# A change to a kernel

A Trainium2 kernel in raw Bass. Each change is traced through the code before it is run; then its result is given, and at the end why.

## The inputs

From the reference program:

~~~python
kernel_name = 'mk_adj_ffn_d2_adj_r2_13e86f'
~~~

The reference program's inputs, by name, type and shape:

~~~text
x: float32 [128, 128, 128]
adj: int32 [128, 128]
L0_gnn_W: float32 [128, 128]
L0_gnn_a: float32 [256, 1]
L0_ffn_gamma: float32 [128]
L0_ffn_beta: float32 [128]
L0_ffn_Wr: float32 [128, 8]
L0_ffn_br: float32 [8]
L0_ffn_W1: float32 [8, 128, 256]
L0_ffn_b1: float32 [8, 256]
L0_ffn_W2: float32 [8, 256, 128]
L0_ffn_b2: float32 [8, 128]
L1_gnn_W: float32 [128, 128]
L1_gnn_a: float32 [256, 1]
L1_ffn_router_w: float32 [32, 128]
L1_ffn_router_b: float32 [32]
L1_ffn_W1: float32 [32, 128, 32]
L1_ffn_b1: float32 [32, 32]
L1_ffn_W2: float32 [32, 32, 128]
L1_ffn_b2: float32 [32, 128]
~~~

## The kernel

This version passes the check below. Parts that the changes do not touch are left out, as marked.

~~~python
from contextlib import ExitStack
import concourse.bass as bass
from concourse import mybir
F32 = mybir.dt.float32
BF16 = mybir.dt.bfloat16
I32 = mybir.dt.int32
U32 = mybir.dt.uint32
ALU = mybir.AluOpType
ACT = mybir.ActivationFunctionType
AX = mybir.AxisListType
P = 128
NGRAPH = 128
G = 4
T = G * P
NG = NGRAPH // G
NTOK = NGRAPH * P
E0, H0 = 8, 256
E1, H1 = 32, 32
EPS = 1e-5
SLOPE = (0.2, 0.01)
MASKED = -(2.0 ** 100)
REGION = NTOK + 2 * P
# ... lines 23 to 28 stand in the diff
RA = ROW
NOWHERE = 1 << 20
EW = H0 + 2
PW = 2 * EW
VW = H1 + 1 + P
XW = P + 1
TWOS = [(t, 2) for t in range(0, NTILE[0] - 1, 2)] + [(t, 1) for t in range(NTILE[0] // 2 * 2, NTILE[0])]
OF_TILE = [(j, t - a) for j, (a, k) in enumerate(TWOS) for t in range(a, a + k)]
NX, NS, ND = 7, 10, 4
APART = 6
def first_of_two(n):
    return 0 if n % NS < (n - APART) % NS else 1
BATCH = [[(2 * b, 2) for b in range(NG // 2)] for l in range(2)]
ORDER = [(l * NG + g, k) for l in range(2) for g, k in BATCH[l]]
OF_GROUP = {g + d: b for b, (g, k) in enumerate(ORDER) for d in range(k)}
LAST = {g + k - 1: b for b, (g, k) in enumerate(ORDER)}
def parts(b):
    g, k = ORDER[b]
    i = g % NG + k - 1 + 6
    if k < 4:
        return i, i, i, i + 1
    return (i, i + 1, i + 2, i + 3) if i < NG - 1 else (i, i + 1, i + 1, i + 2)
PART = [[{parts(b)[p]: b for b in range(len(ORDER)) if ORDER[b][0] // NG == l} for p in range(4)] for l in range(2)]
RB = 4 * G
LOGITS = (T - G * E0, T - G * E1)
def program(nc, x, adj, W_0, a_0, gamma, beta, Wr, br, W1_0, b1_0, W2_0, b2_0,
            W_1, a_1, rw, rb, W1_1, b1_1, W2_1, b2_1, out):
    with ExitStack() as ctx:
        def sb(name, shape, dt=F32):
            return ctx.enter_context(nc.sbuf_tensor(name, shape, dt))
        sems = {}
        def sem(name):
            if name not in sems:
                sems[name] = ctx.enter_context(nc.semaphore(name))
            return sems[name]
        def after(eng, name, n, per=1, k=None):
            if n >= 0:
                eng.wait_ge(sem(name), per * n + (per if k is None else k))
# ... lines 67 to 69 left out
        xs0 = nc.dram_tensor("xs0", [DUMMY[0] + P, ROW], F32, kind="Internal").ap()
        xs1 = nc.dram_tensor("xs1", [DUMMY[1] + P, ROW], F32, kind="Internal").ap()
        xs = (xs0, xs1)
# ... lines 73 to 81 left out
        eps = sb("eps", [P, 2, 2 * G])
# ... lines 83 to 85 left out
        neghalf = sb("neghalf", [P, 2 * G])
# ... lines 87 to 107 left out
        vt = sb("vt", [P, E1, VW])
# ... lines 109 to 165 left out
        cum = [sb(f"cum{s}", [P, 2 * E1]) for s in range(2)]
        ge = sb("ge", [P, 2, E1])
        gc = sb("gc", [P, 2, E1])
        bk = sb("bk", [P, 2])
        start = sb("start", [P, 2])
        off = sb("off", [P, 2])
        ohb = sb("ohb", [P, 2, E1])
        rb_ = sb("rb_", [P, E1])
        rbs = sb("rbs", [P, 2])
        sgs = sb("sgs", [P, 2])
        ta = sb("ta", [P, 2])
        tb = sb("tb", [P, 2])
        tc = sb("tc", [P, 2])
        td = sb("td", [P, 2])
        fillf = sb("fillf", [P, E1])
        filli = [sb(f"filli{l}", [P, E1], I32) for l in range(2)]
        tabf = [sb(f"tabf{l}", [P, 4, 2]) for l in range(2)]
        tab = [sb(f"tab{l}", [8, P], I32) for l in range(2)]
        hqT = [sb(f"hqT{s}", [H1 + 1, T]) for s in range(2)]
        with ExitStack() as early:
            def raw(name, shape, dt=F32):
                return early.enter_context(nc.sbuf_tensor(name, shape, dt))
            adj_i = raw("adj_i", [P, P], I32)
            adj_f = raw("adj_f", [P, P])
            arow = raw("arow", [P, 2, 2, P])
            wprod = raw("wprod", [P, 2, 2, P])
            w1raw = raw("w1raw", [P, E0 * H0])
# ... lines 193 to 199 stand in the diff
            xi = [fm(f"xi{s}", [P, ROW]) for s in range(NXI)]
            wt = [fm(f"wt{s}", [P, PW]) for s in range(NW)]
            xn = [fm(f"xn{s}", [P, P]) for s in range(2)]
            xnT = [fm(f"xnT{s}", [P, P]) for s in range(2)]
            hT = [fm(f"hT{s}", [P, 4, P]) for s in range(2)]
            xr = [fm(f"xr{s}", [P, P]) for s in range(3)]
            ya = [fm(f"ya{s}", [P, P]) for s in range(2)]
            ob = fm("ob", [P, NO, XW])
            st2 = [fm(f"st2_{s}", [P, 6]) for s in range(2)]
            mv2 = [fm(f"mv2_{s}", [P, 2, 2]) for s in range(2)]
            ve2 = fm("ve2", [P, 2])
# ... lines 211 to 221 stand in the diff
            return nc.values_load_multi_w_load_instructions(
                ap, engines=[engine], min_val=0, max_val=top,
                skip_runtime_bounds_check_because="the table is made from counts of rows")[1]
        def column(engine, l, k, t, top):
            n = min(8, NTILE[l] - t)
# ... lines 227 to 233 stand in the diff
        @block.sync
        def _(sp):
            def const(name, dst_, src):
                sp.dma_start(dst_, src).then_inc(sem(name), 16)
            def load(n):
                l, g = divmod(n, NG)
                after(sp, "x1", n - NX)
                sp.dma_start(xb[n % NX][:, :, 0:(P, XW)[l]], xg[l][g]).then_inc(sem(f"x_in{n % NX}"), 16)
            def fills(l, half):
                sp.wait_ge(sem("fill_row"), l + 1)
                for r in numbers(mybir.EngineType.SP, filli[l][0:1, 16 * half:min(16 * half + 16, NB[l])], DUMMY[l] - P):
                    sp.dma_start(xs[l][bass.ds(r, P), :], pad[:, :]).then_inc(sem(f"filled{l}"), 16)
            def scattered(l):
                for s in range(NS):
                    uses = sum(1 for n in range((l + 1) * NG) if n % NS == s)
                    sp.wait_ge(sem(f"scattered{s}"), 16 * G * uses)
                sp.wait_ge(sem(f"filled{l}"), 16 * (NB[l] + 1))
            load(0)
            const("graph_in", wraw[0][:, 0:P], W_0)
            const("graph_in", wraw[1][:, 0:P], W_1)
            for l, a in enumerate((a_0, a_1)):
                const("graph_in", arow[:, l, :, :], a.rearrange("(o k f) u -> o k (f u)", o=1, k=2).broadcast_to([P, 2, P]))
            const("adj_in", adj_i[:, :], adj)
            load(1)
            const("route_in", gcol[:, :], gamma.rearrange("(p u) -> p u", u=1))
            const("route_in", bcol[:, :], beta.rearrange("(p u) -> p u", u=1))
            const("route_in", wr_sb[:, :], Wr)
# ... lines 261 to 269 left out
                      W2_0[:, c * P:(c + 1) * P, :].rearrange("e p d -> p e d"))
            const("b2_in", b2raw[:, :], b2_0.rearrange("(u e) d -> u (e d)", u=1).broadcast_to([P, E0 * P]))
            const("v_in", v1raw[:, :].rearrange("p (e h) -> p e h", e=E1), W1_1.rearrange("e d h -> d e h"))
            sp.wait_ge(sem("vt_zero"), 1)
            const("v2_in", vt[0:H1, :, H1 + 1:VW], W2_1.rearrange("e h d -> h e d"))
            const("v2_in", vt[H1:H1 + 1, :, H1 + 1:VW], b2_1.rearrange("(u e) d -> u e d", u=1))
            sp.dma_start(vt[0:H1, :, H1], b1_1.rearrange("e h -> h e"), allow_slow_non_contiguous=True).then_inc(sem("v2_in"), 16)
            sp.wait_ge(sem("pad"), 2)
            for l in range(2):
                sp.dma_start(xs[l][DUMMY[l]:DUMMY[l] + P, :], pad[:, :]).then_inc(sem(f"filled{l}"), 16)
            pairs = [(a, b) for a in range(E0) for b in range(a + 1, E0)]
            for n in range(NX, NG):
                load(n)
                if n == NX + 1:
                    sp.wait_ge(sem("w1c"), 1)
                    sp.wait_ge(sem("spare"), 4)
                for k in range(max(2 * (n - NX - 1), 0), min(2 * (n - NX - 1) + 2, len(pairs))):
                    for h in range(2):
                        sp.dma_start(wpd[k * P:(k + 1) * P, h * EW:(h + 1) * EW],
                                     w1c[:, pairs[k][h], :]).then_inc(sem("wpd"), 16)
            fills(0, 0)
            scattered(0)
            sp.wait_ge(sem("wpd"), 16 * 2 * len(pairs))
            sp.wait_ge(sem("table"), 1)
            for t in range(NTILE[0]):
                if t >= NXI:
                    sp.wait_ge(*rows_out(t - NXI))
# ... lines 297 to 306 stand in the diff
            fills(1, 0)
            scattered(1)
            sp.wait_ge(sem("table"), 2)
            for t in range(NTILE[1]):
                j, q = divmod(t, 4)
                if q == 0 and j >= NXQ:
# ... lines 313 to 319 stand in the diff
        @block.gpsimd
        def _(pool):
            pool.memset(ident[:, :], 0.0).then_inc(sem("zeroed"), 1)
            pool.wait_ge(sem("zeroed"), 1)
            pool.affine_select(out=ident[:, :], in_=ident[:, :], compare_op=ALU.not_equal, fill=1.0, base=0,
                               pattern=[[-1, P]], channel_multiplier=1).then_inc(sem("ident"), 1)
            pool.memset(neghalf[:, :], -0.5)
            for h in range(2):
                pool.memset(eps[:, h, h * G:(h + 1) * G], EPS)
                pool.memset(eps[:, h, (1 - h) * G:(2 - h) * G], EPS * EPS / (1.0 + EPS))
            pool.memset(eps1[:, :], EPS).then_inc(sem("eps"), 1)
            def spreads(l, i):
                n = l * NG + i
                enters, leaves = l == 0 and i + 1 < NG, i >= 5
                h = first_of_two(n + 1)
                after(pool, "moments", n + 1)
                if enters:
                    after(pool, "xn_g", n + 1 - NS)
                if leaves:
                    m = n - 5
                    s = m % NS
                    if m >= NS:
                        pool.wait_ge(sem(f"scattered{s}"), 16 * G * (m // NS))
                after(pool, "rstd", n)
                own = slice(0, 2 * G) if enters and leaves else slice(h * G, (h + 1) * G) if enters else slice((1 - h) * G, (2 - h) * G)
                e = eps[:, h, own] if l == 0 else eps1[:, :]
                v = var[:, own] if l == 0 else mv[:, :, 1]
                pool.tensor_tensor(ve[:, own], v, e, ALU.add).then_inc(sem("var_eps"), 1)
                after(pool, "var_eps", n + 1)
                if enters and leaves:
                    low, high = sorted([(n + 1) % NS, s])
                    column_ = [RA, RS] if low != s else [RS, RA]
                    (whole, half, row) = staged[:, low:high + 1:high - low, :, RS].ap
                    lower = staged[:, low, :, column_[0]]
                    to = bass.AP(tensor=lower.tensor, offset=lower.offset,
                                 ap=[list(whole), [half[0] + column_[1] - column_[0], 2], list(row)])
                    pool.tensor_tensor(to, ve[:, :].rearrange("p (h g) -> p h g", h=2),
                                       neghalf[:, :].rearrange("p (h g) -> p h g", h=2), ALU.pow).then_inc(sem("rstd"), 1)
                else:
                    to = stag[(n + 1) % NS][:, :, RA] if enters else stag[s][:, :, RS]
                    pool.tensor_tensor(to, ve[:, own], neghalf[:, own], ALU.pow).then_inc(sem("rstd"), 1)
# ... lines 361 to 363 left out
            pool.wait_ge(sem("eps"), 1)
# ... lines 365 to 367 left out
            for k, (a, b) in enumerate((a, b) for a in range(E0) for b in range(a + 1, E0)):
# ... lines 369 to 377 left out
                               pattern=[[1, P]], channel_multiplier=-1)
            pool.wait_ge(sem("pad"), 1)
            pool.memset(pad[:, ID:ID + 1].bitcast(I32), NOWHERE).then_inc(sem("pad"), 1)
            pool.memset(vt[:, :, :], 0.0).then_inc(sem("vt_zero"), 1)
            def scatter(n, half):
                l, g = divmod(n, NG)
                s, b = n % NS, OF_GROUP[n]
                after(pool, "dst", b)
                after(pool, "ids", n)
                for q in (2 * half, 2 * half + 1):
                    c = (n - ORDER[b][0]) * G + q
                    pool.indirect_dma_start(out=xs[l], out_offset=bass.IndirectOffsetOnAxis(ap=dst[b % ND][:, c:c + 1], axis=0),
                                            in_=stag[s][:, q, 0:ROW], in_offset=None).then_inc(sem(f"scattered{s}"), 16)
            def graph_layer(l):
                leave = {}
                step = 0
                for g, k in BATCH[l]:
                    for d in range(k):
                        step = max(step + 1, parts(OF_GROUP[l * NG + g])[3])
                        leave[step] = g + d
                for i in range(max(leave) + 1):
                    if (0, 5)[l] <= i < NG + 5:
                        spreads(l, i)
                    if l == 0 and i == 3:
                        pool.wait_ge(sem("b2_in"), 16)
                        pool.tensor_scalar(b2s[:, :], b2raw[:, :], -1.0, None, ALU.add).then_inc(sem("b2_less"), 1)
                    if i in leave:
# ... lines 405 to 421 stand in the diff
                for q in range(4):
                    pool.indirect_dma_start(out=orow, out_offset=bass.IndirectOffsetOnAxis(
                        ap=xq[j % NXQ][:, q, ID:ID + 1].bitcast(U32), axis=0),
                        in_=oq[j % NOQ][:, q, :], in_offset=None, bounds_check=NTOK - 1,
                        oob_is_err=False).then_inc(sem(f"stored{j % NOQ}"), 16)
        @block.vector
        def _(dve):
            links = [0]
            def link(op):
                op.then_inc(sem("link"), 1)
                links[0] += 1
                dve.wait_ge(sem("link"), links[0])
            def settled():
                dve.wait_ge(sem("link"), links[0])
            def mark(op):
                op.then_inc(sem("link"), 1)
                links[0] += 1
                return op
            def stats(half, src):
                for q in range(G):
                    last = dve.bn_stats(st[:, half * G + q, :], src[:, q, 0:P])
                mark(last)
            def stats1(m):
                for q in range(G):
                    last = dve.bn_stats(st[:, q, :], stag[m % NS][:, q, 0:P])
                link(last)
                after(dve, "var_eps", m + APART - 1)
# ... lines 449 to 451 left out
            def spread_parts(i):
                enters, leaves = i + 1 < NG, i >= 5
                h = first_of_two(i + 1)
                own = slice(0, 2 * G) if enters and leaves else slice(h * G, (h + 1) * G) if enters else slice((1 - h) * G, (2 - h) * G)
                def one():
                    settled()
                    mark(dve.tensor_tensor(dm[:, own], st[:, own, 1], st[:, own, 4], ALU.subtract))
                    mark(dve.tensor_tensor(sm[:, own], st[:, own, 2], st[:, own, 5], ALU.add))
# ... lines 460 to 462 left out
                def three():
                    settled()
                    after(dve, "var_eps", i)
                    dve.scalar_tensor_tensor(var[:, own], sm[:, own], 1.0 / P, qm[:, own], ALU.mult, ALU.add).then_inc(sem("moments"), 1)
# ... lines 467 to 473 left out
            dve.tensor_scalar(cmat[:, :], ident[:, :], -1.0 / P, None, ALU.add)
# ... lines 475 to 490 left out
            def routing_weights(part):
# ... lines 492 to 495 left out
                elif part == 1:
                    dve.wait_ge(sem("rwT_ps"), 1)
                    dve.tensor_copy(rwT[:, :], SM[:, 0:E1]).then_inc(sem("rwT"), 1)
                else:
# ... lines 500 to 502 left out
                    dve.tensor_tensor(cl[0][:, :], SM[:, E0 + E1:E0 + E1 + E0], brrow[:, :], ALU.add).then_inc(sem("wrc"), 1)
            def tables(part):
                if part == 1:
                    return numbers_ready()
                for s in range(2):
                    dve.memset(hqT[s][H1:H1 + 1, :], 1.0)
            def numbers_ready():
# ... lines 510 to 514 left out
                for l in range(2):
                    dve.tensor_copy(first[l][:, :, 0], regf[:, 0:NB[l] // 2])
                    dve.tensor_scalar(first[l][:, :, 1], regf[:, 0:NB[l] // 2], -1.0, -(REGION - 1.0), ALU.mult, ALU.add)
# ... lines 518 to 521 left out
            def expert_weights(part):
# ... lines 523 to 527 left out
                elif part == 3:
                    dve.wait_ge(sem("w1_in"), 16 * 2)
                    dve.tensor_scalar(w1g[:, :], w1raw[:, :], gk[:, 0:1], None, ALU.mult).then_inc(sem("w1g"), 1)
                elif part == 1:
                    dve.wait_ge(sem("b1_ps"), 1)
                    dve.tensor_tensor(b1t[:, :], AB[1][0:E0 * 2, 0:P], b1row[:, :], ALU.add).then_inc(sem("b1t"), 1)
# ... lines 534 to 549 left out
            def residual(n):
# ... lines 551 to 555 left out
                if l == 0:
                    link(dve.scalar_tensor_tensor(qq[:, :, :], ee[:, :, :], 1.0, xb[n % NX][:, :, 0:P], ALU.min, ALU.add))
                    dve.tensor_tensor(to, qq[:, :, :], rl[:, :, :], ALU.add).then_inc(sem("x1"), 1)
                else:
                    dve.tensor_tensor(to, xb[n % NX][:, :, 0:P], rl[:, :, :], ALU.add).then_inc(sem("x1"), 1)
# ... lines 561 to 586 left out
            def first0(b, k):
                E = E0
                L = ge3(lg, k, E)
                link(dve.tensor_tensor(L, ge3(lgb, k, E), rows(cl[0], k, E), ALU.add))
                best(L, k, E, powers, ma, k1)
            def second0(b, k):
# ... lines 593 to 595 left out
                link(dve.scalar_tensor_tensor(L, ge3(la, k, E), -1e38, L, ALU.mult, ALU.add))
                best(L, k, E, powers, mb, k2)
            def pair0(b, k):
                w = k * G
                mark(dve.tensor_tensor(ka[:, 0:w], k1[:, 0:w], k2[:, 0:w], ALU.add))
# ... lines 601 to 607 left out
            def route1(b, k):
                E = E1
                link(dve.tensor_tensor(ge3(lg, k, E), ge3(lgb, k, E), rows(cl[1], k, E), ALU.add))
# ... lines 611 to 613 left out
            def places(b):
# ... lines 615 to 620 left out
                dve.tensor_tensor(new[:, 0:B], old[:, 0:B], r[:, w, :], ALU.add).then_inc(sem("base"), 1)
                dve.tensor_tensor(ge3(pos, k, B), r[:, 0:w, :], old[:, 0:B].unsqueeze(1).broadcast_to([P, w, B]),
                                  ALU.add).then_inc(sem("ranks_read"), 1)
                if l == 0:
                    after(dve, "th", b)
                    h = 0
                    while h < k:
# ... lines 628 to 630 left out
                        dve.tensor_scalar(staged[:, s:s + run, :, WLO], t, 0.5, 0.5, ALU.mult, ALU.add)
                        dve.tensor_scalar(staged[:, s:s + run, :, WHI], t, -0.5, 0.5, ALU.mult, ALU.add)
# ... lines 633 to 635 left out
                if b >= ND:
                    for m in range(ORDER[b - ND][0], sum(ORDER[b - ND])):
                        dve.wait_ge(sem(f"scattered{m % NS}"), 16 * G * (m // NS + 1))
                with nc.allow_low_precision(reason="row numbers are whole and below 2**24"):
# ... lines 640 to 642 left out
            def tile_table(l):
# ... lines 644 to 649 left out
                dve.tensor_tensor(filli[l][:, 0:B], fillf[:, 0:B], sh, ALU.add).then_inc(sem("fill_row"), 1)
                link(dve.tensor_tensor(cnt[:, 0:B], end, f, ALU.subtract))
                link(dve.tensor_scalar(cnti[:, 0:B], cnt[:, 0:B], P - 1.0, None, ALU.add))
# ... lines 653 to 656 left out
                for k in range(5):
                    a, d = cum[k % 2], cum[(k + 1) % 2]
                    link(dve.tensor_tensor(d[:, E1:E1 + B], a[:, E1:E1 + B], a[:, E1 - 2 ** k:E1 - 2 ** k + B], ALU.add))
# ... lines 660 to 665 left out
                link(dve.tensor_tensor(rb_[:, 0:B], rb_[:, 0:B], sh, ALU.add))
# ... lines 667 to 674 left out
                link(dve.scalar_tensor_tensor(tb[:, :], ta[:, :], float(P), rbs[:, :], ALU.mult, ALU.add))
                link(dve.tensor_scalar(ta[:, :], bk[:, :], float(B), float(DUMMY[l]), ALU.is_equal, ALU.mult))
                dve.tensor_tensor(tabf[l][:, 0, :], ta[:, :], tb[:, :], ALU.add)
                link(dve.tensor_scalar(bk[:, :], bk[:, :], B - 1.0, None, ALU.min))
                last = dve.tensor_scalar(tabf[l][:, 1, :], bk[:, :], float((P, VW)[l]), None, ALU.mult)
                if l == 0:
                    link(dve.tensor_scalar(ta[:, :], bk[:, :], 7.0, None, ALU.is_ge))
                    for thr in (13.0, 18.0, 22.0, 25.0, 27.0):
                        link(dve.scalar_tensor_tensor(ta[:, :], bk[:, :], thr, ta[:, :], ALU.is_ge, ALU.add))
                    dve.tensor_scalar(tabf[0][:, 2, :], ta[:, :], float(P), None, ALU.mult)
                    link(dve.tensor_scalar(tb[:, :], ta[:, :], -0.5, 7.5, ALU.mult, ALU.add))
                    link(dve.tensor_tensor(tb[:, :], tb[:, :], ta[:, :], ALU.mult))
                    link(dve.tensor_tensor(tc[:, :], bk[:, :], tb[:, :], ALU.subtract))
                    link(dve.scalar_tensor_tensor(td[:, :], tc[:, :], 1.0, ta[:, :], ALU.add, ALU.add))
# ... lines 689 to 692 left out
                dve.tensor_copy(tab[l][0:n, :], SM[0:n, 0:P]).then_inc(sem("table"), 1)
            def graph_layer(l):
                at = 0 if l == 0 else len(BATCH[0])
                for i in range(NG + 8):
# ... lines 697 to 725 left out
                        weights(n - 2, moments[1:])
                    elif i > 1:
                        for part in moments[1:]:
                            part()
                    if i in PART[l][3]:
                        places(PART[l][3][i])
                    if 0 <= i - 6 < NG:
                        logits(n - 6)
                        if n - 6 in LAST:
                            after(dve, "lg", n - 6)
                    if l == 0:
                        for p, part in enumerate((first0, second0, pair0)):
                            if i in PART[0][p]:
                                b = PART[0][p][i]
                                part(b, ORDER[b][1])
                    elif i in PART[1][0]:
                        b = PART[1][0][i]
                        route1(b, ORDER[b][1])
                    if 0 < i - 1 < NG:
                        scores(n - 1)
                    if 0 <= i - 4 < NG:
                        residual(n - 4)
                        after(dve, "x1", n - 4)
                        if l == 0:
                            stats(1 - first_of_two(n - 4 + APART), stag[(n - 4) % NS])
                        else:
                            stats1(n - 4)
# ... lines 753 to 759 stand in the diff
            experts = [[], []]
            def biased(t, h):
                if t % 8 == 0:
                    experts[h] = column(mybir.EngineType.DVE, 0, 2 + h, t, (E0 - 1) * P)
                if h == 1:
                    after(dve, "biased", 2 * t)
                to, x = xr[t % 3][:, :], xi[t % NXI]
                dve.scalar_tensor_tensor(to, b2s[:, bass.ds(experts[h][t % 8], P)], x[:, (WLO, WHI)[h]:(WLO, WHI)[h] + 1],
                                         x[:, 0:P] if h == 0 else to, ALU.mult, ALU.add).then_inc(sem("biased"), 1)
            scaled(0)
            dve.wait_ge(sem("b2_less"), 1)
            for i in range(NTILE[0] + 5):
                if i + 1 < NTILE[0]:
                    scaled(i + 1)
                if i < NTILE[0]:
                    t = i
                    after(dve, "xn_ps", t)
                    after(dve, "l1", t - 2)
                    dve.tensor_copy(xnT[t % 2][:, :], TX[t % 2]).then_inc(sem("xnT"), 1)
                if i >= 5:
                    t = i - 5
                    after(dve, "l2_read", t)
                    after(dve, "ob", t - 2)
                    dve.bn_stats(st2[t % 2][:, :], ob[:, t % NO, 0:P]).then_inc(sem("st2"), 1)
                t = i - 4
                s = t % NXI
                if 0 <= t < NTILE[0]:
                    after(dve, "l2", t)
                    if t >= NO:
                        dve.wait_ge(*rows_out(t - NO))
                    after(dve, "biased", 2 * t + 1)
                    dve.scalar_tensor_tensor(ya[t % 2][:, :], YB[t % 2][:, 0:P], xi[s][:, WLO:WLO + 1], xr[t % 3][:, :],
                                             ALU.mult, ALU.add).then_inc(sem("ya"), 1)
                if 0 <= i - 3 < NTILE[0]:
                    biased(i - 3, 0)
                if 0 <= t < NTILE[0]:
                    after(dve, "ya", t)
                    dve.scalar_tensor_tensor(ob[:, t % NO, 0:P], YB[t % 2][:, P:2 * P], xi[s][:, WHI:WHI + 1], ya[t % 2][:, :],
                                             ALU.mult, ALU.add).then_inc(sem("l2_read"), 1)
                if 0 <= i - 3 < NTILE[0]:
                    biased(i - 3, 1)
                if i >= 5:
                    t = i - 5
                    j, q = OF_TILE[t]
                    if q == 0:
                        after(dve, "x2_ve", j - 2)
                    after(dve, "st2", t)
                    dve.bn_aggr(mv2[j % 2][:, q, :], st2[t % 2][:, :]).then_inc(sem("ob"), 1)
            graph_layer(1)
# ... lines 809 to 819 stand in the diff
                        dve.wait_ge(sem(f"stored{j % NOQ}"), 16 * 4 * (j // NOQ))
                    dve.scalar_tensor_tensor(oq[j % NOQ][:, :, :], YQ[j % 2][:, :].rearrange("p (g f) -> p g f", g=G), 0.0, xq[j % NXQ][:, :, 0:P], ALU.max,
                                             ALU.add).then_inc(sem("oq"), 1)
        @block.scalar
        def _(act):
            act.wait_ge(sem("ident"), 1)
            act.activation(identb[:, :], ident[:, :], ACT.Copy).then_inc(sem("identb"), 1)
            def spare(k):
                after(act, "spare_ps", k)
                if k < 4:
                    act.activation(w1c[:, 2 * k:2 * k + 2, 0:H0], TP[:, :].rearrange("p (e h) -> p e h", e=2),
                                   ACT.Copy).then_inc(sem("spare"), 1)
                else:
                    act.wait_ge(sem("v2_in"), 16 * 3)
                    act.activation(vt[:, (k - 4) * 16:(k - 3) * 16, 0:H1], TP[:, :].rearrange("p (e h) -> p e h", e=16),
                                   ACT.Copy).then_inc(sem("spare"), 1)
            def graph_layer(l):
                for i in range(NG + 8):
                    n = l * NG + i
                    if 0 <= i - 1 < NG:
                        after(act, "tx_ps", n - 1)
                        after(act, "s_ps", n - 2)
                        act.activation(xT[:, :], TP[:, :], ACT.Copy).then_inc(sem("xT"), 1)
                    if l == 0 and i - 1 in PART[0][2]:
                        b = PART[0][2][i - 1]
                        after(act, "hd", b)
                        act.activation(th[:, 0:ORDER[b][1] * G], hd[:, 0:ORDER[b][1] * G], ACT.Tanh).then_inc(sem("th"), 1)
                    if 0 <= i - 2 < NG:
# ... lines 848 to 851 left out
                        for q in range(G):
                            act.activation(p1[:, q, :], S[:, q, :], ACT.Exp, bias=nm[:, q:q + 1])
                            last = act.activation(p2[:, q, :], S[:, q, :], ACT.Exp, bias=nm[:, q:q + 1], scale=SLOPE[l])
# ... lines 855 to 857 left out
                    if 0 <= i - 4 < NG:
# ... lines 859 to 862 left out
                        for q in range(G):
# ... lines 864 to 866 left out
                            last = act.activation(rl[:, q, :], z, ACT.Relu, scale=rinv[m % 3][:, q:q + 1])
                        last.then_inc(sem("er"), 1)
                    if 0 <= i - 5 < NG:
                        after(act, "x1_ps", n - 5)
                        after(act, "lg_ps", n - 6)
                        act.activation(x1T[:, :], XP[:, :], ACT.Copy).then_inc(sem("x1T"), 1)
                    if i < NG:
# ... lines 874 to 877 left out
                        for q in range(G):
                            inverse = stag[n % NS][:, q, RA:RA + 1] if l == 0 else xb[n % NX][:, q, P:XW]
                            last = act.activation(xs_[:, q, :], xb[n % NX][:, q, 0:P], ACT.Copy, scale=inverse)
                        last.then_inc(sem("xn_g"), 1)
                    if 0 <= i - 1 < NG:
                        m = n - 1
                        after(act, "h_ps", m)
                        after(act, "att_ps", m - 3)
                        act.activation(hg[m % 3][:, :], HB[:, :], ACT.Copy).then_inc(sem("hg"), 1)
                    if 0 <= i - 2 < NG:
                        after(act, "pt_ps", n - 2)
                        after(act, "att_ps", n - 3)
                        act.activation(pt[:, :], XP[:, :], ACT.Copy).then_inc(sem("pt"), 1)
            def fills(l):
                act.wait_ge(sem("fill_row"), l + 1)
                for r in numbers(mybir.EngineType.Activation, filli[l][0:1, 16:NB[l]], DUMMY[l] - P):
                    act.dma_start(xs[l][bass.ds(r, P), :], pad[:, :]).then_inc(sem(f"filled{l}"), 16)
            graph_layer(0)
            fills(0)
            for t in range(NTILE[0]):
                after(act, "l1", t)
                after(act, "l2", t - 2)
                for j in range(4):
                    c = (j // 2) * EW + H0 + j % 2
                    last = act.activation(hT[t % 2][:, j, :], HID[t % 2][:, j, :], ACT.Gelu, bias=wt[t % NW][:, c:c + 1])
                last.then_inc(sem("gelu"), 1)
            graph_layer(1)
# ... lines 905 to 933 stand in the diff
            for l in range(2):
                last = pe.matmul(SM[:, l * (P + 2):(l + 1) * (P + 2)], cmat[:, :], wraw[l][:, :], start=(l == 0), stop=(l == 1),
                                 skip_group_check=True)
            last.then_inc(sem("wcat_ps"), 1)
            pe.wait_ge(sem("identb"), 1)
            def routing_weights(part):
                if part == 0:
                    pe.wait_ge(sem("route_in"), 16 * 6)
                    pe.transpose(SM[:, 0:E1], rw_row[:, :], ident[0:E1, 0:E1]).then_inc(sem("rwT_ps"), 1)
                    return
                pe.wait_ge(sem("gk"), 1)
                pe.wait_ge(sem("rwT"), 1)
                pe.matmul(SM[:, 0:E0], cmat[:, :], wrg[:, :], start=True, stop=False, skip_group_check=True)
                pe.matmul(SM[:, E0:E0 + E1], cmat[:, :], rwT[:, :], start=False, stop=False, skip_group_check=True)
                pe.matmul(SM[:, E0 + E1:E0 + E1 + E0], bcol[:, 0:1].broadcast_to([P, P]), wr_sb[:, :], start=False, stop=True,
                          skip_group_check=True).then_inc(sem("wrc_ps"), 1)
            def first_bias(part):
                if part == 0:
                    pe.wait_ge(sem("w1_in"), 16 * 2)
                    pe.wait_ge(sem("bdiag"), 1)
                    for k in range(E0 * 2):
                        last = pe.matmul(AB[1][0:E0 * 2, 0:P], bdiag[:, k, :], w1raw[:, k * P:(k + 1) * P], start=(k == 0),
                                         stop=(k == E0 * 2 - 1))
                    last.then_inc(sem("b1_ps"), 1)
                else:
                    pe.wait_ge(sem("b1t"), 1)
                    pe.transpose(AB[1][:, P:P + E0 * 2], b1t[:, :], ident[0:E0 * 2, 0:E0 * 2]).then_inc(sem("b1_ps"), 1)
# ... lines 961 to 972 left out
            def graph_layer(l):
                E = (E0, E1)[l]
                B = NB[l]
                for i in range(NG + 8):
                    n = l * NG + i
                    if 0 <= i - 1 < NG:
# ... lines 979 to 984 left out
                        for q in range(G):
                            c = slice(q * P, (q + 1) * P)
# ... lines 987 to 995 left out
                        for q in range(G):
                            c = slice(q * P, (q + 1) * P)
# ... lines 998 to 1000 left out
                    if 0 <= i - 3 < NG:
# ... lines 1002 to 1007 left out
                        for q in range(G):
                            c = slice(q * P, (q + 1) * P)
# ... lines 1010 to 1047 left out
                        last.then_inc(sem("rank_ps"), 1)
                    if 0 <= i - 4 < NG:
                        m = n - 4
                        after(pe, "x1", m)
                        after(pe, "pt", min(n - 2, l * NG + NG - 1))
                        after(pe, "x1T", m - 1)
                        turn(XP, stag[m % NS], "x1_ps")
                w = 8 if l == 0 else 4
                pe.wait_ge(sem("tabf"), l + 1)
                pe.transpose(SM[0:w, 0:P], tabf[l][:, :, :].rearrange("p k c -> p (k c)")[:, 0:w], ident[:, :]).then_inc(sem("tab_ps"), 1)
            graph_layer(0)
            pe.wait_ge(sem("table"), 1)
            pe.wait_ge(sem("w2_in"), 16 * 2)
            for i in range(NTILE[0] + 3):
                if i < NTILE[0]:
                    t = i
                    after(pe, "xn", t)
                    after(pe, "xnT", t - 2)
                    pe.transpose(TX[t % 2], xn[t % 2][:, :], ident[:, :]).then_inc(sem("xn_ps"), 1)
                if 0 <= i - 1 < NTILE[0]:
                    t = i - 1
                    pe.wait_ge(sem(f"wt_in{t % NW}"), 16 * (t // NW + 1))
                    after(pe, "xnT", t)
                    after(pe, "gelu", t - 2)
                    for j in range(4):
                        c = (j // 2) * EW + (j % 2) * P
                        last = pe.matmul(HID[t % 2][:, j, :], wt[t % NW][:, c:c + P], xnT[t % 2][:, :], start=(j == 0),
                                         stop=(j == 3), skip_group_check=True)
# ... lines 1076 to 1106 stand in the diff
                if j < QUADS:
                    after(pe, "vq", j)
                    after(pe, "xnqT", j)
                    after(pe, "hqT", j - 2)
                    for q in range(4):
                        last = pe.matmul(HQ[j % 2][0:H1, q * P:(q + 1) * P], vq[j % NVQ][:, q, 0:H1],
                                         xnqT[:, q * P:(q + 1) * P], start=(q == 0), stop=(q == 3), skip_group_check=True)
                    last.then_inc(sem("hq_ps"), 1)
_INS = ["x", "adj", "L0_gnn_W", "L0_gnn_a", "L0_ffn_gamma", "L0_ffn_beta", "L0_ffn_Wr", "L0_ffn_br", "L0_ffn_W1",
        "L0_ffn_b1", "L0_ffn_W2", "L0_ffn_b2", "L1_gnn_W", "L1_gnn_a", "L1_ffn_router_w", "L1_ffn_router_b",
        "L1_ffn_W1", "L1_ffn_b1", "L1_ffn_W2", "L1_ffn_b2"]
def kernel(**inputs):
    import numpy as np
    import concourse.bacc as bacc
    from concourse.bass_utils import run_bass_kernel_spmd
    nc = bacc.Bacc("TRN2", target_bir_lowering=False, num_devices=1)
    arrays, args = {}, []
    for name in _INS:
        a = np.ascontiguousarray(inputs[name])
        arrays[f"in_{name}"] = a
        args.append(nc.dram_tensor(f"in_{name}", a.shape, mybir.dt.from_np(a.dtype), kind="ExternalInput").ap())
    o = nc.dram_tensor("out", [NGRAPH, P, P], F32, kind="ExternalOutput").ap()
    program(nc, *args, o)
    r = run_bass_kernel_spmd(nc, [arrays], core_ids=[0])
    return r.results[0]["out"]
~~~

## The check

Each version is built for the chip and then run in the instruction-level simulator with its race detector on. The run must end, and the outputs must be finite and agree with the reference within bounds. A version can fail by a data race, a semaphore race, a deadlock, NaN or inf, wrong values, a read of memory that it has not written, or a refusal by the build. The simulator fills memory that was never written with NaN and refuses most reads of bytes that still belong to an earlier tile. The race detector takes semaphore waits and drains, with what follows from them, as order. Queue order serves between TensorE's matmuls and transposes, except in the row-tile case below; on another engine it does not order a compute instruction's write after an earlier compute instruction's read, whatever the distance. It also counts as data races, when nothing orders them, two engines on one PSUM bank and 32-partition quadrant, reads included; two matmuls from different row tiles of one tiling mode into one bank and quadrant; and two Pool instructions in which different Q7 cores both read or both write the same 16 partitions, the cores being counted from each operand's start partition. A wait on an engine's compute instruction covers its earlier compute instructions. Most reads of SBUF or PSUM bytes last written under another tensor's name are refused, padding included.

## Change 1, to the kernel above

~~~diff
--- before.py
+++ after.py
@@ -23,6 +23,8 @@
 NB = (E0 * (E0 - 1) // 2, E1)
 NTILE = (NTOK // P + NB[0] - 1, NTOK // P + NB[1])
 QUADS = NTILE[1] // 4
+SECOND = {i: i - 2 for i in range(3, QUADS + 2)}
+SECOND[1] = 0
 DUMMY = (NB[0] // 2 * REGION, NB[1] // 2 * REGION)
 ROW = 132
 WLO, WHI, RS, ID = 128, 129, 130, 131
@@ -193,7 +195,7 @@
             w1g = raw("w1g", [P, E0 * H0])
             b2raw = raw("b2raw", [P, E0 * P])
             v1raw = raw("v1raw", [P, E1 * H1])
-        NXI, NW, NO = 20, 6, 10
+        NXI, NW, NO = 20, 6, 14
         with ExitStack() as first_mixture:
             def fm(name, shape):
                 return first_mixture.enter_context(nc.sbuf_tensor(name, shape, F32))
@@ -211,11 +213,11 @@
         TX = [bank[0][:, 0:P], bank[1][:, 0:P]]
         HID = [bank[2][:, :].rearrange("p (j s) -> p j s", j=4), bank[3][:, :].rearrange("p (j s) -> p j s", j=4)]
         YB = [bank[4][:, 0:2 * P], bank[5][:, 0:2 * P]]
-        NXQ, NOQ, NVQ = 8, 4, 5
+        NXQ, NOQ, NVQ = 12, 8, 5
         xq = [sb(f"xq{s}", [P, G, ROW]) for s in range(NXQ)]
         xnq = sb("xnq", [P, G, P])
         xnqT = sb("xnqT", [P, T])
-        vq = [sb(f"vq{s}", [P, G, VW]) for s in range(NVQ)]
+        vq = [sb(f"vq{s}", [P, G, H1 + 1]) for s in range(NVQ)]
         oq = [sb(f"oq{s}", [P, G, P]) for s in range(NOQ)]
         TQ, HQ, YQ = bank[0], bank[1:3], bank[3:5]
         def numbers(engine, ap, top):
@@ -227,7 +229,8 @@
             return numbers(engine, tab[l][2 * k + t // P:2 * k + t // P + 1, t % P:t % P + n], top)
         def rows_out(t):
             j = OF_TILE[t][0]
-            return sem(f"x2_out{j % 4}"), 16 * sum(TWOS[a][1] for a in range(j % 4, j + 1, 4))
+            return sem(f"x2_out{j % 8}"), 16 * sum(TWOS[a][1] for a in range(j % 8, j + 1, 8))
+        vflat = vt[:, :, :].rearrange("p e c -> p (e c)")
         def g4(t):
             return t[:, :].rearrange("p (g f) -> p g f", g=G)
         block = ctx.enter_context(nc.Block())
@@ -297,10 +300,10 @@
                 if t % 8 == 0:
                     row = column(mybir.EngineType.SP, 0, 0, t, DUMMY[0])
                     wrow = column(mybir.EngineType.SP, 0, 1, t, (NB[0] - 1) * P)
-                sp.dma_start(xi[t % NXI][:, :], xs0[bass.ds(row[t % 8], P), :]).then_inc(sem(f"xi_in{t % NXI}"), 16)
+                sp.dma_start(xi[t % NXI][:, :], xs0[bass.ds(row[t % 8], P), :]).then_inc(sem(f"tile_in{t % NXI}"), 16)
                 after(sp, "gelu", t - NW)
                 sp.dma_start(wt[t % NW][:, :], wpd[bass.ds(wrow[t % 8], P), :]).then_inc(sem(f"wt_in{t % NW}"), 16)
-            for t in range(NTILE[0] - 7, NTILE[0], 2):
+            for t in range(NTILE[0] - 15, NTILE[0], 2):
                 sp.wait_ge(*rows_out(t))
             for n in range(NG, 2 * NG):
                 load(n)
@@ -313,7 +316,7 @@
                     sp.wait_ge(sem(f"stored{(j - NXQ) % NOQ}"), 16 * G * ((j - NXQ) // NOQ + 1))
                 if t % 8 == 0:
                     row = column(mybir.EngineType.SP, 1, 0, t, DUMMY[1])
-                sp.dma_start(xq[j % NXQ][:, q, :], xs1[bass.ds(row[t % 8], P), :]).then_inc(sem(f"xq_in{j % NXQ}"), 16)
+                sp.dma_start(xq[j % NXQ][:, q, :], xs1[bass.ds(row[t % 8], P), :]).then_inc(sem(f"tile_in{j % NXQ}"), 16)
             for s in range(NOQ):
                 uses = sum(1 for j in range(QUADS) if j % NOQ == s)
                 sp.wait_ge(sem(f"stored{s}"), 16 * G * uses)
@@ -405,17 +408,26 @@
                         scatter(l * NG + leave[i], 0)
                         scatter(l * NG + leave[i], 1)
             graph_layer(0)
-            for j, (a, k) in enumerate(TWOS):
-                after(pool, "ob", a + k - 1)
-                after(pool, "x2_rstd", j - 1)
-                pool.tensor_tensor(ve2[:, 0:k], mv2[j % 2][:, 0:k, 1], eps[:, 0, 0:k], ALU.add).then_inc(sem("x2_ve"), 1)
-                after(pool, "x2_ve", j)
-                pool.tensor_tensor(ob[:, a % NO:a % NO + k, P], ve2[:, 0:k], neghalf[:, 0:k], ALU.pow).then_inc(sem("x2_rstd"), 1)
+            def rows_leave(j, half):
+                a, k = TWOS[j]
                 after(pool, "x2_rstd", j)
-                for t in range(a, a + k):
+                for t in range(a + half, min(a + half + 1, a + k)):
                     pool.indirect_dma_start(out=x2d, out_offset=bass.IndirectOffsetOnAxis(ap=xi[t % NXI][:, ID:ID + 1].bitcast(U32), axis=0),
                                             in_=ob[:, t % NO, :], in_offset=None, bounds_check=NTOK - 1,
-                                            oob_is_err=False).then_inc(sem(f"x2_out{j % 4}"), 16)
+                                            oob_is_err=False).then_inc(sem(f"x2_out{j % 8}"), 16)
+            for j in range(len(TWOS) + 1):
+                if j < len(TWOS):
+                    a, k = TWOS[j]
+                    after(pool, "ob", a + k - 1)
+                    after(pool, "x2_rstd", j - 1)
+                    pool.tensor_tensor(ve2[:, 0:k], mv2[j % 2][:, 0:k, 1], eps[:, 0, 0:k], ALU.add).then_inc(sem("x2_ve"), 1)
+                if j > 0:
+                    rows_leave(j - 1, 0)
+                if j < len(TWOS):
+                    after(pool, "x2_ve", j)
+                    pool.tensor_tensor(ob[:, a % NO:a % NO + k, P], ve2[:, 0:k], neghalf[:, 0:k], ALU.pow).then_inc(sem("x2_rstd"), 1)
+                if j > 0:
+                    rows_leave(j - 1, 1)
             graph_layer(1)
             for j in range(QUADS):
                 after(pool, "oq", j)
@@ -753,7 +765,7 @@
                 tile_table(l)
             graph_layer(0)
             def scaled(t):
-                dve.wait_ge(sem(f"xi_in{t % NXI}"), 16 * (t // NXI + 1))
+                dve.wait_ge(sem(f"tile_in{t % NXI}"), 16 * (t // NXI + 1))
                 after(dve, "xn_ps", t - 2)
                 dve.tensor_scalar(xn[t % 2][:, :], xi[t % NXI][:, 0:P], xi[t % NXI][:, RS:RS + 1], None,
                                   ALU.mult).then_inc(sem("xn"), 1)
@@ -809,11 +821,11 @@
             for i in range(QUADS + 2):
                 j = i
                 if j < QUADS:
-                    dve.wait_ge(sem(f"xq_in{j % NXQ}"), 16 * 4 * (j // NXQ + 1))
+                    dve.wait_ge(sem(f"tile_in{j % NXQ}"), 16 * (len(range(j % NXQ, NTILE[0], NXI)) + 4 * (j // NXQ + 1)))
                     after(dve, "xq_ps", j - 1)
                     dve.tensor_tensor(xnq[:, :, :], xq[j % NXQ][:, :, 0:P],
                                       xq[j % NXQ][:, :, RS:RS + 1].broadcast_to([P, G, P]), ALU.mult).then_inc(sem("xnq"), 1)
-                j = i - 2
+                j = SECOND.get(i, -1)
                 if j >= 0:
                     after(dve, "yq", j)
                     if j >= NOQ:
@@ -905,29 +917,35 @@
             fills(1)
             act.wait_ge(sem("table"), 2)
             act.wait_ge(sem("v2_in"), 16 * 3)
-            vflat = vt[:, :, :].rearrange("p e c -> p (e c)")
-            for i in range(-1, QUADS + 1):
-                j = i + 1
-                if j < QUADS:
-                    if j % 2 == 0:
-                        expert = column(mybir.EngineType.Activation, 1, 1, 4 * j, (E1 - 1) * VW)
-                    after(act, "yq", j - NVQ)
-                    for q in range(4):
-                        last = act.activation(vq[j % NVQ][:, q, :], vflat[:, bass.ds(expert[4 * (j % 2) + q], VW)], ACT.Copy)
-                    last.then_inc(sem("vq"), 1)
-                j = i
-                if 0 <= j < QUADS:
-                    after(act, "xq_ps", j)
-                    after(act, "hq_ps", j - 1)
+            def copies(j):
+                if j % 2 == 0:
+                    expert[:] = column(mybir.EngineType.Activation, 1, 1, 4 * j, (E1 - 1) * VW)
+                after(act, "hq_ps", j - NVQ)
+                after(act, "hqT", j - NVQ)
+                for q in range(4):
+                    last = act.activation(vq[j % NVQ][:, q, :], vflat[:, bass.ds(expert[4 * (j % 2) + q], H1 + 1)], ACT.Copy)
+                last.then_inc(sem("vq"), 1)
+            def inner(j):
+                after(act, "hq_ps", j)
+                after(act, "yq", j - 2)
+                for q in range(4):
+                    c = slice(q * P, (q + 1) * P)
+                    last = act.activation(hqT[j % 2][0:H1, c], HQ[j % 2][0:H1, c], ACT.Relu, bias=vq[j % NVQ][0:H1, q, H1:H1 + 1])
+                last.then_inc(sem("hqT"), 1)
+            expert = []
+            copies(0)
+            copies(1)
+            for i in range(QUADS + 1):
+                if 2 <= i + 1 < QUADS:
+                    copies(i + 1)
+                if i < QUADS:
+                    after(act, "xq_ps", i)
+                    after(act, "hq_ps", i - 1)
                     act.activation(xnqT[:, :], TQ[:, :], ACT.Copy).then_inc(sem("xnqT"), 1)
-                j = i - 1
-                if j >= 0:
-                    after(act, "hq_ps", j)
-                    after(act, "yq", j - 2)
-                    for q in range(4):
-                        c = slice(q * P, (q + 1) * P)
-                        last = act.activation(hqT[j % 2][0:H1, c], HQ[j % 2][0:H1, c], ACT.Relu, bias=vq[j % NVQ][0:H1, q, H1:H1 + 1])
-                    last.then_inc(sem("hqT"), 1)
+                if i == 0:
+                    inner(0)
+                elif i > 1:
+                    inner(i - 1)
         @block.tensor
         def _(pe):
             pe.wait_ge(sem("wraw"), 1)
@@ -1076,31 +1094,35 @@
                     last.then_inc(sem("l1"), 1)
                 if i >= 3:
                     t = i - 3
+                    expert = [numbers(mybir.EngineType.PE, tab[0][2 * h + 4 + t // P:2 * h + 5 + t // P, t % P:t % P + 1], (E0 - 1) * P)[0]
+                              for h in range(2)]
                     after(pe, "gelu", t)
                     after(pe, "l2_read", t - 2)
-                    if t % 8 == 0:
-                        expert = [column(mybir.EngineType.PE, 0, 2 + h, t, (E0 - 1) * P) for h in range(2)]
                     for h in range(2):
-                        e = expert[h][t % 8]
+                        e = expert[h]
                         to = YB[t % 2][:, h * P:(h + 1) * P]
                         for c in range(2):
                             last = pe.matmul(to, hT[t % 2][:, 2 * h + c, :], w2s[:, bass.ds(e + c * E0 * P, P)],
                                              start=(h == 0 and c == 0), stop=(h == 1 and c == 1), skip_group_check=True)
                     last.then_inc(sem("l2"), 1)
             graph_layer(1)
+            pe.wait_ge(sem("table"), 2)
+            pe.wait_ge(sem("v2_in"), 16 * 3)
             for i in range(QUADS + 2):
                 j = i
                 if j < QUADS:
                     after(pe, "xnq", j)
                     after(pe, "xnqT", j - 1)
                     turn(TQ, xnq, "xq_ps")
-                j = i - 2
+                j = SECOND.get(i, -1)
                 if j >= 0:
+                    if j % 2 == 0:
+                        expert = column(mybir.EngineType.PE, 1, 1, 4 * j, (E1 - 1) * VW)
                     after(pe, "hqT", j)
                     after(pe, "oq", j - 2)
                     for q in range(4):
                         last = pe.matmul(YQ[j % 2][:, q * P:(q + 1) * P], hqT[j % 2][0:H1 + 1, q * P:(q + 1) * P],
-                                         vq[j % NVQ][0:H1 + 1, q, H1 + 1:VW], start=(q == 0), stop=(q == 3),
+                                         vflat[0:H1 + 1, bass.ds(expert[4 * (j % 2) + q] + (H1 + 1), P)], start=(q == 0), stop=(q == 3),
                                          skip_group_check=True)
                     last.then_inc(sem("yq"), 1)
                 j = i
~~~

### Trace

**1. The hunks in order.**
- `SECOND` maps a loop trip to a quad. NTILE is (155, 160) and QUADS is 40, so trip 1 gives 0, trip 2 gives nothing, and trips 3..41 give 1..39.
- `NO` goes 10→14, so `ob` grows.
- `NXQ` goes 8→12 and `NOQ` 4→8; `vq` keeps 33 columns instead of 161.
- `rows_out` uses eight `x2_out` semaphores; `vflat` moves to program level.
- `xi_in` and `xq_in` merge into `tile_in`; the SP tail waits from tile 140.
- Pool: the scatters of group j-1 are spread around group j's statistics.
- DVE: `tile_in` thresholds; second half by `SECOND`.
- ACT: `copies`/`inner` reordered, with new slot waits.
- PE: expert numbers loaded per tile in layer 0; in layer 1 the second matmul reads `vt` directly.

**2. `x2_out` and `ob`.** TWOS has 78 entries: 77 pairs, then (154,1). Group j and group j+8 share a semaphore. Can group j+8 satisfy a wait meant for j? Group j+8 holds tiles a+16 and a+17. Before DVE writes ob for tile a+14 it waits `rows_out(t - NO)`, which is tile a, so all of group j. Writing tile a+16 comes later, and the scatter needs that write through `ob`. So group j+8 cannot start until j has landed. Slots: a is even and NO is even, so `a % NO : a % NO + k` never wraps (12:14 at most).

**3. SP tail.** `range(140, 155, 2)` gives 140, 142, ..., 154, which are groups 70..77, and j % 8 takes all eight values. Every semaphore is awaited at its final total, so `load(NG)` reads a complete x2d.

**4. Pool pipeline, layer 0.** At j=0: ve2, no rows, pow 0. At j=1: wait ob tile 3 and x2_rstd 0, ve2, tile 0 leaves, pow 1, tile 1 leaves. At j=77: k=1, group 76 leaves around it. At j=78: `rows_leave(77,0)` sends tile 154; half 1 is `range(155, 155)`, empty. The second write of ve2 follows `after(pool, "x2_rstd", j - 1)`, and each pow follows `x2_ve` j. Deadlock? DVE for tile t waits on the group of t-14, whose half 1 needs at most tile t-11 aggregated; `bn_aggr` for t-11 came at trip t-6, and the write for t is at trip t+4. SP's reload of xi for t waits on t-20, which is looser still. `mv2[j % 2]` is protected by `after(dve, "x2_ve", j - 2)`. No cycle arises.

**5. `tile_in` sharing.** Slot s<20 receives `len(range(s,155,20))` tile loads in layer 0: 8 for s<15, 7 otherwise. For quads, s<12, so the base is 8. DVE waits 16*(8+4*(j//12+1)): quad 0 at 192, quad 12 at 256. Each equals exactly what has been issued so far. Could quad 12's loads meet quad 0's wait? SP waits on `stored` for quad j-12 before reissuing, which follows DVE's use. Could the layer-0 increments be outstanding? The rows_out tail of step 3 comes after DVE consumed every xi. Full multiples are awaited, as the Trainium skill requires of DMA semaphores. Names: +4 `x2_out`, +4 `stored`, −8 `xq_in`, so the semaphore count does not rise.

**6. `stored` with eight slots.** DVE at j≥8 waits `16*4*(j//8)` on stored{j%8}: quad 8 waits 64, all of quad 0. SP at quad 12 waits stored{0} at 64; quad 8's increments there cannot precede 64, since its oq waited for it. This count is unambiguous.

**7. Second mixture, first trips.**
- ACT: copies 0 and 1; trip 0: xnqT 0, inner 0 (hq_ps 0). Trip 1: copies 2, xnqT 1. Trip 2: copies 3, xnqT 2, inner 1. Trip 3: copies 4, xnqT 3, inner 2 (yq 0).
- PE: trip 0: turn 0, HQ 0. Trip 1: turn 1 (xnq 1), second 0 (hqT 0), HQ 1. Trip 2: turn 2, HQ 2 (hqT 0). Trip 3: turn 3 (xnqT 2), second 1 (hqT 1), HQ 3.
- DVE: trip 1: xnq 1, then oq 0 on yq 0. Trip 2: xnq 2 only. Trip 3: xnq 3, oq 1.

PE trip 1 needs xnq 1, which DVE issues before its yq 0 wait. ACT's xnqT 2 needs hq_ps 1, from PE trip 1. Middle trip 20: PE second 18 needs hqT 18, made at ACT trip 19, and oq 16 from DVE trip 18; ACT inner 19 needs yq 17, from PE trip 19. Last: ACT trip 40 does inner 39; PE and DVE trip 41 do quad 39. Every dependency points backwards.

**8. Slot hazards there.** `vq[j % 5]` is now read only by the HQ matmul and by inner's bias; `copies(j)` waits `hq_ps` and `hqT` of j-5, covering both. At trip 5, copies 6 waits hqT 1, issued at trip 2. Inner's bias reads ACT's own earlier write; `hq_ps` j implies PE saw `vq` j, so a semaphore orders it. `hqT[j % 2]` is rewritten after yq j-2, `HQ` after hqT j-2, `YQ` after oq j-2. YQ 0 starts one trip earlier, but hqT 0 puts it after ACT's graph work and `table` 2 after DVE's: no bank conflict with older users of bank 3.

**9. The direct `vt` read.** Offset is at most 31*161+33 = 5024, plus 128 = 5152 = 32*161, in range. Rows 0:33 match hqT's 33 partitions. Columns 33..160 come from two of the three `v2_in` DMAs; PE waits `16 * 3`. ACT's spare writes to columns 0:32 precede hqT 0. The data is fp32 as the old copy was, and a register offset on the moving operand is already used for `w2s`. vq's 33 columns are all written, column 32 included, since `vt` was zeroed and then loaded.

**10. Expert numbers.** Old row 2*(2+h)+t//P equals the new 2h+4+t//P, same column. PE's layer-1 `column` runs on even j, and quads 0..39 come in order, so `expert[4*(j%2)+q]` is right. PE waits `table` 2 first. In ACT `expert` is assigned before `copies(0)` and altered in place, so the closure is valid. Live registers on PE drop from 16 to 2 in layer 0, and are 8 in layer 1.

**11. Space.** xq +8448, oq +8192, vq −10240: +6400 bytes in the last group; ob +2064 in a separate earlier scope. Many allocations are left out, so no total can be formed. Reused bytes: xq, vq and oq are wholly written before reading, after the first mixture drained.

**12. Weighing.** No fault found. The riskiest new access is PE reading `vflat` directly, closed by `pe.wait_ge(sem("v2_in"), 16 * 3)`. The remaining doubt is unseen SBUF space. The forecast is a pass.

Verdict before the run: it passes the check (chance of passing: 85 in 100).

### Result

The version passed the check. It also gave the right result on a Trainium2 chip.

## Why change 1 passed

A near version failed with a semaphore race:

~~~text
SemaphoreRace: Pool (I-5084) increments semaphore 162:x2_out0 from 32 to 48 and is not ordered after SP (I-33234)'s wait for it >= 32, which can be met by Pool (I-5032) (incremented it to 16), Pool (I-5038) (incremented it to 32) and also by Pool (I-5038) (incremented it to 32) and this update: on hardware the wait may pass after either.
~~~

From that version to this one:

~~~diff
--- before.py
+++ after.py
@@ -230,5 +230,5 @@
         def rows_out(t):
             j = OF_TILE[t][0]
-            return sem(f"x2_out{j % 4}"), 16 * sum(TWOS[a][1] for a in range(j % 4, j + 1, 4))
+            return sem(f"x2_out{j % 8}"), 16 * sum(TWOS[a][1] for a in range(j % 8, j + 1, 8))
         vflat = vt[:, :, :].rearrange("p e c -> p (e c)")
         def g4(t):
@@ -304,5 +304,5 @@
                 after(sp, "gelu", t - NW)
                 sp.dma_start(wt[t % NW][:, :], wpd[bass.ds(wrow[t % 8], P), :]).then_inc(sem(f"wt_in{t % NW}"), 16)
-            for t in range(NTILE[0] - 7, NTILE[0], 2):
+            for t in range(NTILE[0] - 15, NTILE[0], 2):
                 sp.wait_ge(*rows_out(t))
             for n in range(NG, 2 * NG):
@@ -415,5 +415,5 @@
                     pool.indirect_dma_start(out=x2d, out_offset=bass.IndirectOffsetOnAxis(ap=xi[t % NXI][:, ID:ID + 1].bitcast(U32), axis=0),
                                             in_=ob[:, t % NO, :], in_offset=None, bounds_check=NTOK - 1,
-                                            oob_is_err=False).then_inc(sem(f"x2_out{j % 4}"), 16)
+                                            oob_is_err=False).then_inc(sem(f"x2_out{j % 8}"), 16)
             for j in range(len(TWOS) + 1):
                 if j < len(TWOS):
~~~

The place most easily broken is the sharing of `x2_out` semaphores between groups of scatters. The message gives the rule: an increment must not be able to help meet a wait meant for earlier ones. The Trainium skill's DMA page warns likewise that two DMAs in flight on one semaphore can fill each other's count.

With `j % 4`, groups 0 and 4 share `x2_out0`. Group 0's two scatters should bring it to 32 (I-5032, I-5038). I-5084, which takes it from 32 to 48, is likely group 4's first scatter. Together with I-5038 it could meet SP's wait while I-5032 is still unfinished.

In the kernel before change 1 `NO` was 10. DVE met `rows_out(0)` in trip 14, before tile 10, and aggregated tile 9 only later in that trip, so group 4 came after group 0. With `NO` at 14 that wait moves to trip 18. Group 4's scatter now needs tile 11's aggregate at the latest, from trip 16, so nothing orders it after group 0.

With `j % 8` the next sharer is group 8, tiles 16 and 17. Tile 17 is aggregated in trip 22, after the trip 18 wait. The tail from tile 140 covers groups 70 to 77, all eight semaphores.

The trace in hindsight. Step 2 decided it: it asked whether group j+8 could satisfy a wait meant for j, and closed that with DVE's `rows_out(t - NO)` before tile a+14, ahead of tile a+16. Step 3 correctly counted the tail, groups 70 to 77. Step 11 rested on allocations left out; the pass settles that the build found space. The chip run also gave the right result, so the direct `vt` read and the reordered quads hold there too. The trace did not note that four semaphores, enough at `NO` of 10, fail at 14; the near version's message shows it.

To carry over. When a ring of buffers is deepened and its scatters share rotating completion semaphores, recheck that the next group on each semaphore still cannot issue until a wait has shown the earlier group landed.
